# A change to a kernel

A Trainium2 kernel in raw Bass. Each change is traced through the code before it is run; then its result is given, and at the end why.

## The inputs

From the reference program:

~~~python
kernel_name = 'mk_xattn_ffn_d4_seqx_r8_194e41'
~~~

The reference program's inputs, by name, type and shape:

~~~text
x: float32 [64, 128, 128]
ctx_1024: float32 [64, 120, 128]
fside_BxSxS2_0: float32 [64, 128, 120]
mask_Bx1xSxS2_ik1: int32 [64, 1, 128, 120]
mask_BxSxS2_bk1: bool [64, 128, 120]
L0_xattn_Wq: float32 [128, 128]
L0_xattn_bq: float32 [128]
L0_xattn_Wk: float32 [128, 128]
L0_xattn_bk: float32 [128]
L0_xattn_Wv: float32 [128, 128]
L0_xattn_bv: float32 [128]
L0_xattn_Wo: float32 [128, 128]
L0_xattn_bo: float32 [128]
L0_xattn_distance_scaling: float32 []
L0_ffn_weight: float32 [128, 128]
L1_xattn_W_q: float32 [128, 128]
L1_xattn_b_q: float32 [128]
L1_xattn_W_k: float32 [128, 128]
L1_xattn_b_k: float32 [128]
L1_xattn_W_v: float32 [128, 128]
L1_xattn_b_v: float32 [128]
L1_xattn_W_o: float32 [128, 128]
L1_xattn_b_o: float32 [128]
L1_ffn_w1: float32 [512, 128]
L1_ffn_conv_w: float32 [512, 1, 3]
L1_ffn_conv_b: float32 [512]
L1_ffn_w2: float32 [128, 512]
L2_xattn_Wq: float32 [128, 128]
L2_xattn_Wk: float32 [128, 128]
L2_xattn_Wv: float32 [128, 128]
L2_xattn_Wo: float32 [128, 128]
L2_xattn_bo: float32 [128]
L2_ffn_W1: float32 [8, 128, 512]
L2_ffn_b1: float32 [8, 512]
L2_ffn_W2: float32 [8, 512, 128]
L2_ffn_b2: float32 [8, 128]
L3_xattn_Wq: float32 [128, 128]
L3_xattn_bq: float32 [128]
L3_xattn_Wk: float32 [128, 128]
L3_xattn_bk: float32 [128]
L3_xattn_Wv: float32 [128, 128]
L3_xattn_bv: float32 [128]
L3_ffn_ln1_weight: float32 [128]
L3_ffn_ln1_bias: float32 [128]
L3_ffn_ln2_weight: float32 [128]
L3_ffn_ln2_bias: float32 [128]
L3_ffn_qkv_weight: float32 [256, 128]
L3_ffn_proj_weight: float32 [128, 128]
L3_ffn_router_weight: float32 [128, 8]
L3_ffn_moe_w1: float32 [8, 128, 512]
L3_ffn_moe_w2: float32 [8, 512, 128]
~~~

## The kernel

This version passes the check below. Parts that the changes do not touch are left out, as marked.

~~~python
from contextlib import ExitStack
import numpy as np
import concourse.bass as bass
from concourse import mybir
F32 = mybir.dt.float32
BF16 = mybir.dt.bfloat16
F16 = mybir.dt.float16
I32 = mybir.dt.int32
U32 = mybir.dt.uint32
U8 = mybir.dt.uint8
ALU = mybir.AluOpType
ACT = mybir.ActivationFunctionType
AX = mybir.AxisListType
P = 128
NB = 64
NC = 120
NH = 16
DH = P // NH
HG = 4
NG = NH // HG
# ... lines 21 to 29 left out
NIN, NOUT = 4, 4
NQ = 4
QB = NB // NQ
# ... lines 33 to 40 left out
def build(nc, d, out):
    with ExitStack() as ctx:
        def sb(name, shape, dt=F32):
            return ctx.enter_context(nc.sbuf_tensor(name, shape, dt))
# ... lines 45 to 51 left out
        ident, hada, onesf = cpack[:, 0:P], cpack[:, P:2 * P], cpack[:, 2 * P:3 * P]
        groupmask, inmask = cpack[:, 3 * P:3 * P + NG], cpack[:, 3 * P + NG:3 * P + NG + HG]
        descend = cpack[:, 3 * P + NG + HG:3 * P + NG + HG + NE]
        behind = cpack[:, 3 * P + NG + HG + NE:3 * P + NG + HG + NE + 2]
        first_slot = cpack[:, 3 * P + NG + HG + NE + 2:3 * P + NG + HG + 2 * NE + 2]
        expert_no = cpack[:, 3 * P + NG + HG + 2 * NE + 2:3 * P + NG + HG + 3 * NE + 2]
        token_row = cpack[:, 3 * P + NG + HG + 3 * NE + 2:]
        identb = sb("identb", [P, P], BF16)
        causal4 = sb("causal4", [P, 2, 4, P], BF16)
# ... lines 61 to 67 stand in the diff
        rows = sb("rows", [P, 2, P])
        stats = sb("stats", [P, NB, 6])
        rstd = sb("rstd", [P, NB])
        nmr = sb("nmr", [P, NB])
        t1 = sb("t1", [P, NB])
# ... lines 73 to 82 stand in the diff
        vpad = sb("vpad", [P, 2, HG, P])
        negmax = sb("negmax", [P, 2, NH])
        mparts = sb("mparts", [P, 2, P], BF16)
# ... lines 86 to 92 stand in the diff
        workb = ffb[:, 0, :].rearrange("p (a n) -> p a n", a=4)
        qT = ffb[:, 1, :].rearrange("p (a n) -> p a n", a=4)
        ff_flat = ffb[:, :, :].rearrange("p a n -> p (a n)")
        dist4 = ff_flat[:, 0:24 * NC].rearrange("p (b c n) -> p b c n", b=2, c=4)
        mask4_raw = ff_flat[:, 0:16 * NC].bitcast(I32).rearrange("p (b c n) -> p b c n", b=2, c=4)
        mask4_u8 = ff_flat[:, 0:4 * NC].bitcast(U8).rearrange("p (b c n) -> p b c n", b=2, c=4)
        mask4 = ff_flat[:, 16 * NC:24 * NC].rearrange("p (b c n) -> p b c n", b=2, c=4)
# ... lines 100 to 122 left out
        hid = ex[:, :, :].rearrange("p a (c n) -> p a c n", c=FC)
        ra, rb, rc_, rd = (work[:, k, :].rearrange("p (s e) -> p s e", e=NE) for k in range(4))
        selbf = workb[:, 0, :]
        ps = ctx.enter_context(nc.psum_tensor("ps", [P, 8, 512], F32))
# ... lines 127 to 134 stand in the diff
        b_dram = nc.dram_tensor("b_dram", [NB, P, 3 * NC], BF16, kind="Internal").ap()
        slots = nc.dram_tensor("slots", [NE * CAP, ROW], F32, kind="Internal").ap()
        z = nc.dram_tensor("z", [NZ, P], F32, kind="Internal").ap()
# ... lines 138 to 144 stand in the diff
        S = {n: ctx.enter_context(nc.semaphore(n)) for n in names}
        ATT = [0, 1, 2, 3, 4]
        USES = {n: ATT for n in names}
        USES.update({n: [0, 1, 2, 3] for n in ("xn_ready", "xbo_ready", "ctx_in0", "ctx_in1")})
        USES.update({n: [0, 1, 3] for n in ("bias_ready",)})
# ... lines 150 to 155 stand in the diff
        USES.update({n: [10, 11] for n in ("f_mm", "f_q", "f_qT", "f_qTs", "f_out", "f_nrm", "f_o")})
        USES.update({n: [11] for n in ("f_act", "f_scale")})
        def nth(name, s, i, k=1, n=1):
            return (USES[name].index(s) * NB + i) * n + k
        def nth_dma(name, s, t):
            return 16 * (USES[name].index(s) * (NB // 2) + t + 1)
        def bc(ap, n):
            return ap.unsqueeze(1).to_broadcast([ap.shape[0], n, ap.shape[1]])
        def bl(ap, n):
            return ap.unsqueeze(2).to_broadcast([ap.shape[0], ap.shape[1], n])
        def high(ap):
            return ap.bitcast(BF16).rearrange("p (n two) -> p n two", two=2)[:, :, 1]
        def item(I, k):
            t, j = I
            return t + (j + k) // 2, (j + k) % 2
        def num(I):
            return 2 * I[0] + I[1]
        def at(tensor, i):
            if isinstance(i, int):
                return tensor[:, i, :]
            return tensor[:, bass.ds(i, 1), :].rearrange("p a n -> p (a n)")
# ... lines 177 to 198 left out
        def _(sp):
            sp.dma_start(cpack[:], d["cpack"]).then_inc(S["consts_in"], 16)
            sp.dma_start(h_all[:, 32:42, :], d["bpack"]).then_inc(S["consts_in"], 16)
            sp.dma_start(h_all[:, 42:42 + HG, :], d["selpack"]).then_inc(S["consts_in"], 16)
# ... lines 203 to 214 left out
            sp.dma_start(ex[0:3, 1, 0:FF], d["convb"].to_broadcast([3, FF])).then_inc(S["weights_in"], 16)
            sp.dma_start(b1c[:], d["b1c"]).then_inc(S["weights_in"], 16)
            sp.dma_start(b2c[:], d["b2c"]).then_inc(S["weights_in"], 16)
            for c in range(4):
                part = slice(c * NB // 4, (c + 1) * NB // 4)
                sp.dma_start(logs[:, part, :], d["dist"][part].rearrange("b q k -> q b k")
                             ).then_inc(S[f"dist_in{c}"], 16)
            sp.dma_start(w1_sb[:], d["L2_W1"].rearrange("e p f -> p e f")).then_inc(S["moe_w_in"], 16)
            for e in range(NE):
                sp.dma_start(w2_sb[:, e, :, :],
                             d["L2_W2"][e].rearrange("(c p) n -> p c n", p=P)).then_inc(S["moe_w_in"], 16)
# ... lines 226 to 232 stand in the diff
                    for r in range(4):
                        sp.dma_start(raw[32 * r:32 * r + 32, j, :, :],
                                     src[bass.ds(num(I), 1)].rearrange("a (c i) k -> i (a c) k", c=4)
                                     ).then_inc(S[f"bias_in{j}"], 16)
                if s == 4:
                    for c in range(2):
                        sp.dma_start(xn[c * NB:(c + 1) * NB, j, :],
                                     u_dram[:, bass.ds(2 * num(I) + c, 1), :].rearrange("s a n -> s (a n)")
                                     ).then_inc(S[f"u_in{j}"], 16)
            def attention(s):
                if s:
                    sp.wait_ge(S["stage_go"], GO[s])
                sp.dma_start(wm[:], d["wm"][s].rearrange("m p n -> p m n")).then_inc(S["stage_w_in"], 16)
                sp.dma_start(rows[:], d["rows"][s].unsqueeze(0).to_broadcast([P, 2, P])).then_inc(S["stage_w_in"], 16)
# ... lines 247 to 250 left out
                def bias_out(I):
                    t, j = I
                    sp.wait_ge(S["bias3_ready"], nth("bias3_ready", s, num(I)))
                    sp.sem_inc(S["sp_step"], 1)
                    sp.dma_start(b_dram[bass.ds(num(I), 1)].rearrange("a q n -> (a q) n"),
                                 bparts[:, j, :, :].rearrange("p m n -> p (m n)")).then_inc(S[f"b_out{j}"], 16)
                def bias_back(I, used):
                    t, j = I
                    if used:
                        sp.wait_ge(S["b_ready"], nth("b_ready", s, num(I) - 2))
                        sp.sem_inc(S["sp_step"], 1)
                    sp.wait_ge(S[f"b_out{j}"], nth_dma("b_out0", s, t))
                    for r in range(4):
                        sp.dma_start(dist4[32 * r:32 * r + 32, j, :, :],
                                     b_dram[bass.ds(num(I), 1)].rearrange("a (c i) n -> i (a c) n", c=4)
                                     ).then_inc(S[f"b4_in{j}"], 16)
                if s == 0:
                    bias_out((0, 0))
                    bias_out((0, 1))
                    bias_back((0, 0), False)
                    bias_out((1, 0))
# ... lines 272 to 278 stand in the diff
                    sp.sem_inc(S["sp_step"], 1)
                    att_loads(s, item(I, 2))
                reload((0, 0))
                def body(I, has):
                    if has(3):
                        reload(item(I, 1))
# ... lines 285 to 291 left out
                def store_y(I):
                    sp.wait_ge(S["x_done"], nth("x_done", s, num(I)))
                    sp.sem_inc(S["sp_step"], 1)
# ... lines 295 to 313 left out
            sp.dma_start(rows[:], d["rows"][5].unsqueeze(0).to_broadcast([P, 2, P])).then_inc(S["stage_w_in"], 16)
# ... lines 315 to 319 left out
            for j in range(2):
                sp.wait_ge(S[f"y_out{j}"], 2 * nth_dma("y_out0", 4, NB // 2 - 1))
            sp.dma_start(rows[:], d["rows"][6].unsqueeze(0).to_broadcast([P, 2, P])).then_inc(S["stage_w_in"], 16)
# ... lines 323 to 346 left out
        def _(pe):
# ... lines 348 to 351 left out
            def attention(s):
                nk = nkeys(s)
                def bias4(j, part=0):
# ... lines 355 to 358 left out
                    return causal4[:, 0 if s == 2 else 1, :, 0:nk]
                def turn(I, first=False):
                    t, j = I
                    i = num(I)
                    if not first:
                        pe.wait_ge(S["q_ready"], nth("q_ready", s, i - 1))
# ... lines 365 to 383 stand in the diff
                    t, j = I
                    pe.matmul(v_ps[0:nk, :], kv_src(j), wm[:, 2, :], start=True, stop=True
                              ).then_inc(S["vproj_ready"], 1)
                def scores_by_query(I, first, half):
                    t, j = I
                    i = num(I)
                    if half == 0:
                        pe.wait_ge(S["q_ready"], nth("q_ready", s, i))
                        pe.wait_ge(S["k_ready"], nth("k_ready", s, i))
                        if s in (1, 3):
                            pe.wait_ge(S["bias_ready"], nth("bias_ready", s, i))
                        if s == 0:
                            pe.wait_ge(S[f"b4_in{j}"], 4 * nth_dma("b4_in0", s, t))
                    if half or not first:
                        pe.wait_ge(S["max_ready"], nth("max_ready", s, i, 2 * half, NG))
                    pe.sem_inc(S["pe_step"], 1)
                    for m in range(4):
                        for c in range(2):
                            of = slice((2 * half + c) * 32, (2 * half + c) * 32 + 32)
                            pe.matmul(a_ps[c][32 * m:32 * m + 32, 0:HG * nk], identb[of, of], bc(bias4(j)[of, m, :], HG),
                                      start=True, stop=False, skip_group_check=True)
                    for c in range(2):
                        g = 2 * half + c
                        of = slice(g * 32, g * 32 + 32)
                        pe.matmul(a_ps[c][:, 0:HG * nk], high(qs[of, j, :]), high(kblk[of, j, 0:HG * nk]),
                                  start=False, stop=True, skip_group_check=True).then_inc(S["a_ready"], 1)
                def turn_max(I):
                    t, j = I
                    pe.wait_ge(S["mparts_ready"], nth("mparts_ready", s, num(I), 2, 2))
                    pe.transpose(mT_ps, mparts[:, j, :], identb[:]).then_inc(S["mT_out"], 1)
                def bank(g):
                    return b_ps[g // 2][0:nk, (g % 2) * 512:(g % 2) * 512 + 512]
                def scores_by_key(I, first):
                    t, j = I
                    i = num(I)
                    if not first:
                        pe.wait_ge(S["e_ready"], nth("e_ready", s, i - 1, 2, 2))
                    parts = 3 if s == 0 else 1
                    for part in range(parts):
                        for m in range(4):
                            for g in range(NG):
                                of = slice(g * 32, g * 32 + 32)
# ... lines 426 to 432 stand in the diff
                            pe.matmul(bank(g)[:, k * P:(k + 1) * P], kblk[of, j, k * nk:(k + 1) * nk], qs[of, j, :],
                                      start=False, stop=False, skip_group_check=True)
                def less_max(I):
                    t, j = I
                    pe.wait_ge(S["mT_ready"], nth("mT_ready", s, num(I)))
                    for k in range(HG):
                        for g in range(NG):
                            of = slice(g * 32, g * 32 + 32)
# ... lines 441 to 505 stand in the diff
            def wait4(name, s, t, j, back_by=0):
                pe.wait_ge(S[name], nth(name, s, 4 * t + j - back_by))
            def hadamard_ffn():
                def four(name, I, k=3):
                    pe.wait_ge(S[name], nth(name, 10, 4 * num(I) + k))
                def turn(I, used):
                    if used:
                        four("f_xT", item(I, -1))
                    for k in range(4):
                        four("f_nrm", I, k)
                        pe.transpose(ps[:, 0, k * P:(k + 1) * P], nrm4[:, I[1], k, :], ident).then_inc(S["f_T"], 1)
# ... lines 517 to 549 left out
            def conv_ffn():
                def turn(I, used):
                    for k in range(2):
                        pair("f_xn", I, k)
                        if used and not k:
                            pair("f_xT", item(I, -1))
                        pe.transpose(ps[:, 6, k * P:(k + 1) * P], xn[:, 2 * I[1] + k, :], ident
                                     ).then_inc(S["f_T"], 1)
                def conv(I, used):
                    for k in range(2):
# ... lines 560 to 564 left out
                        for tap in range(3):
                            mm = pe.matmul(ps[:, j, :], xqT[:, j, tap:tap + P], wconv[:, tap, :],
                                           start=False, stop=tap == 2)
                        mm.then_inc(S["f_mm"], 1)
                def turn_hidden(I, used):
                    for k in range(2):
# ... lines 571 to 573 left out
                        for c in range(FC):
                            mm = pe.transpose(ps[:, 4, 256 * k + 64 * c:256 * k + 64 * c + 64].bitcast(BF16),
                                              workb[:, 2 * I[1] + k, c * P:(c + 1) * P], identb[:])
                        mm.then_inc(S["f_qT"], 1)
                def down(I, used):
                    for k in range(2):
# ... lines 580 to 582 left out
                        for c in range(FC):
                            mm = pe.matmul(ps[:, 5, k * P:(k + 1) * P], qT[:, 2 * I[1] + k, c * P:(c + 1) * P],
                                           w2q[:, c, :], start=c == 0, stop=c == FC - 1)
                        mm.then_inc(S["f_out"], 1)
# ... lines 587 to 597 left out
            def expert_ffn():
                def turn(t, bank):
                    for j in range(4):
                        wait4("f_xn", 12, t, j)
                        if bank is None:
                            wait4("f_xT", 12, t, j, 4)
                        elif not j:
                            wait4("f_xT", 12, t, 3, 4)
                        o = ps[:, j, 0:P] if bank is None else ps[:, bank, j * P:(j + 1) * P]
                        pe.transpose(o, xn[:, j, :], ident).then_inc(S["f_T"], 1)
# ... lines 608 to 626 left out
                def down(u):
# ... lines 628 to 630 left out
                    for c in range(FC):
                        pe.wait_ge(S["f_gelu"], u * FC + c + 1)
                        mm = pe.matmul(ps[:, 4 + u % 2, :], w2_sb[:, e, c, :], hid[:, u % 2, c, :],
                                       start=c == 0, stop=c == FC - 1)
                    mm.then_inc(S["f_down"], 1)
# ... lines 636 to 648 left out
            def moe():
                for c in range(NQ):
                    logits(c)
                    of = ps[:, 4 + c % 2, :]
# ... lines 653 to 658 left out
                def turn(g):
                    pe.wait_ge(S[f"slot_in{g % NIN}"], 16 * (g // NIN + 1))
                    if g >= 2:
                        pe.wait_ge(S["m_xg"], g - 1)
                    for j in range(4):
                        mm = pe.transpose(ps[:, 6 + g % 2, j * P:(j + 1) * P], slot_in[:, g % NIN, j, 0:P], ident)
                    mm.then_inc(S["m_T"], 1)
# ... lines 666 to 672 left out
                def down(g):
# ... lines 674 to 677 left out
                    for r in range(4):
                        for c in range(FC):
                            mm = pe.matmul(ps[:, 4 + g % 2, r * P:(r + 1) * P], hid[:, g % 2, c, r * P:(r + 1) * P],
                                           w2_sb[:, e, c, :], start=c == 0, stop=c == FC - 1)
                    mm.then_inc(S["f_down"], 1)
# ... lines 683 to 691 left out
            def logits(c):
                if c >= 2:
                    pe.wait_ge(S["routed"], c - 1)
                for t in range(c * QB // 4, (c + 1) * QB // 4):
                    for j in range(4):
                        wait4("f_xn", 13, t, j)
                        wait4("f_xT", 13, t, j, 4)
                        pe.transpose(ps[:, j, 0:P], at(xT_all, 4 * t + j), ident).then_inc(S["f_T"], 1)
# ... lines 700 to 714 left out
        def _(act):
# ... lines 716 to 718 left out
            def attention(s):
                nk = nkeys(s)
# ... lines 721 to 728 stand in the diff
                    act.activation(qs[:, j, :], front[:, 0:P], ACT.Identity, bias=qbias[:, s:s + 1],
                                   scale=QSCALE[s]).then_inc(S["q_ready"], 1)
                def copy_max(I):
# ... lines 732 to 737 stand in the diff
                    act.activation(ex[0:nk, j, c * 1024:(c + 1) * 1024], b_ps[c][0:nk, :], ACT.Exp
                                   ).then_inc(S["e_ready"], 1)
                def norm_in(I, wait=True):
# ... lines 741 to 743 left out
                    if wait:
                        act.wait_ge(S["T_ready"], nth("T_ready", s, num(I) - 2))
                    act.activation(xn[:, j, :], at(x, num(I)), ACT.Identity, bias=col(nmr, num(I)),
                                   scale=col(rstd, num(I))).then_inc(S["xn_ready"], 1)
                def body(I, has):
                    if has(1):
# ... lines 750 to 759 stand in the diff
                norm_in((0, 0), False)
                norm_in((0, 1), False)
# ... lines 762 to 766 left out
            def turned(s, dst):
                def f(t):
                    for j in range(4):
                        act.wait_ge(S["f_T"], nth("f_T", s, 4 * t + j))
                        act.copy(dst(t, j), ps[:, j, 0:P]).then_inc(S["f_xT"], 1)
                return f
            def hadamard_ffn():
                def four(name, I, k=3):
                    act.wait_ge(S[name], nth(name, 10, 4 * num(I) + k))
                def body(I, has):
# ... lines 777 to 784 left out
                    if has(2):
                        far = item(I, 2)
# ... lines 787 to 789 left out
                        for k in range(4):
                            act.copy(nT4[:, far[1], k, :], ps[:, 0, k * P:(k + 1) * P]).then_inc(S["f_xT"], 1)
# ... lines 792 to 800 left out
            def conv_ffn():
# ... lines 802 to 810 left out
                def body(I, has):
                    if has(3):
                        norm(item(I, 3), has(1))
                    if has(1):
                        nxt = item(I, 1)
# ... lines 816 to 828 left out
                    if has(2):
                        far = item(I, 2)
# ... lines 831 to 838 left out
            def expert_ffn():
                act.wait_ge(S["stage_go"], GO[12])
                act.wait_ge(S["cleared"], 32)
                copy = turned(12, lambda t, j: at(xT_all, 4 * t + j))
                with act.Fori(0, NB // 8) as t:
                    copy(t)
                for u in range(2 * NE):
# ... lines 846 to 851 left out
                    if u < NE:
                        t = NB // 8 + u
                        act.wait_ge(S["f_T"], nth("f_T", 12, 4 * t + 3))
                        for j in range(4):
                            act.copy(at(xT_all, 4 * t + j), ps[:, 6, j * P:(j + 1) * P]).then_inc(S["f_xT"], 1)
            def hidden_in():
                def norm(dst, src, done):
                    with act.Fori(0, NB // 8) as t:
                        for j in range(8):
                            i = 8 * t + j
                            act.activation(at(dst, i), at(src, i), ACT.Identity, bias=col(nmr, i),
                                           scale=col(rstd, i)).then_inc(S[done], 1)
# ... lines 864 to 868 left out
            def moe():
                copy = turned(13, lambda t, j: work[:, j, 0:P])
# ... lines 871 to 877 left out
                for c in range(NQ):
# ... lines 879 to 882 left out
                    first, last = c * QB // 4, (c + 1) * QB // 4
# ... lines 884 to 924 left out
        def _(dve):
            chain = [0]
            def link(ins):
                chain[0] += 1
                ins.then_inc(S["dve_step"], 1)
                dve.wait_ge(S["dve_step"], chain[0])
            class Loop:
# ... lines 932 to 934 left out
                def turn(self, t):
                    self.t, self.k = t, 0
# ... lines 937 to 975 left out
            dve.tensor_copy(causal4[:].rearrange("p a c n -> p (a c) n"), h_all[:, 32:40, :])
            dve.tensor_copy(trib[:], h_all[:, 40, :])
# ... lines 978 to 987 stand in the diff
            link(dve.scalar_tensor_tensor(dscale[:], dscale[:], -1.0, dscale[:], ALU.mult, ALU.min))
            for c in range(2):
# ... lines 990 to 1021 left out
            def attention(s):
                nk = nkeys(s)
                def keys(I):
                    t, j = I
                    dve.wait_ge(S["proj_ready"], nth("proj_ready", s, num(I)))
                    dve.wait_ge(S["q_ready"], nth("q_ready", s, num(I)))
                    dve.scalar_tensor_tensor(
                        kblk[:, j, 0:HG * nk].rearrange("p (a n) -> p a n", a=HG), bc(front[:, P:P + nk], HG),
                        cols[:, 2 * s + 1:2 * s + 2], bl(inmask, nk), ALU.add, ALU.mult
                    ).then_inc(S["k_ready"], 1)
# ... lines 1032 to 1042 stand in the diff
                    i = num(I)
                    for g in groups:
                        dve.wait_ge(S["a_ready"], nth("a_ready", s, i, g + 1, NG))
                        dve.tensor_reduce(negmax[:, j, HG * g:HG * g + HG],
                                          a_ps[g % 2][:, 0:HG * nk].rearrange("p (a n) -> p a n", a=HG),
                                          AX.X, ALU.max, negate=True).then_inc(S["max_ready"], 1)
                def max_parts(I):
                    t, j = I
                    i = num(I)
                    dve.wait_ge(S["max_ready"], nth("max_ready", s, i, NG, NG))
# ... lines 1053 to 1055 left out
                    if s == 3:
                        dve.tensor_scalar(hi, whole, -MASKED / 2, None, ALU.min).then_inc(S["mparts_ready"], 1)
                        dve.wait_ge(S["mparts_ready"], nth("mparts_ready", s, i, 1, 2))
                        dve.scalar_tensor_tensor(low, whole, -MASKED / 2, hi, ALU.min, ALU.subtract
                                                 ).then_inc(S["mparts_ready"], 1)
                    else:
                        dve.tensor_copy(hi, whole).then_inc(S["mparts_ready"], 1)
                        dve.wait_ge(S["mparts_ready"], nth("mparts_ready", s, i, 1, 2))
                        dve.tensor_tensor(low, whole, hi, ALU.subtract).then_inc(S["mparts_ready"], 1)
# ... lines 1065 to 1091 stand in the diff
                    i = num(I)
                    if s < 4:
                        dve.wait_ge(S["x_done"], nth("x_done", s, i))
# ... lines 1095 to 1106 stand in the diff
                        if s == 4 and has(-4):
# ... lines 1108 to 1119 stand in the diff
                if s < 4:
                    chain[0] += NB
                    dve.wait_ge(S["dve_step"], chain[0])
# ... lines 1123 to 1180 left out
            def conv_ffn():
# ... lines 1182 to 1211 left out
                def add_out(I):
                    j = 2 * I[1]
                    for k in range(2):
# ... lines 1215 to 1217 left out
                        dve.scalar_tensor_tensor(at(x, i), ps[:, 5, k * P:(k + 1) * P], sc[:, j + k, 3:4],
                                                 at(x, i), ALU.mult, ALU.add).then_inc(S["f_o"], 1)
# ... lines 1220 to 1232 left out
            def expert_ffn():
                def norm(t):
                    for j in range(4):
                        dve.wait_ge(S["f_T"], nth("f_T", 12, 4 * t + j - 4))
                        normalise(xn[:, j, :], 4 * t + j).then_inc(S["f_xn"], 1)
                L = Loop(NB // 4, 8)
                def add_back(t):
# ... lines 1240 to 1245 left out
                    dve.sem_inc(S["f_back"], 4)
# ... lines 1247 to 1285 left out
            def moe():
# ... lines 1287 to 1391 left out
                for g in range(NGR):
# ... lines 1393 to 1396 left out
                    dve.tensor_tensor(y_out[:, g % NOUT, :, :], ps[:, 4 + g % 2, :].rearrange("p (a n) -> p a n", a=4),
                                      bl(pick_c[:, g % NOUT, 1, :], P), ALU.mult).then_inc(S["m_y"], 1)
# ... lines 1399 to 1427 left out
        def _(pool):
            def settled():
                pool.sem_inc(S["pool_step"], 1)
            def attention(s):
                nk = nkeys(s)
                def bias(I, used):
# ... lines 1434 to 1437 left out
                    if s == 0:
                        if used:
                            pool.wait_ge(S[f"b_out{j}"], nth_dma("b_out0", s, t - 1))
                        pool.wait_ge(S["bln_ready"], nth("bln_ready", s, i))
                        settled()
                        pool.tensor_tensor(biasf[:, j, :], at(logs, i), dscale[:, 0:1].to_broadcast([P, NC]), ALU.mult
                                           ).then_inc(S["biasf_ready"], 1)
                        pool.wait_ge(S["biasf_ready"], nth("biasf_ready", s, i))
                        settled()
                        pool.tensor_copy(bparts[:, j, 0, :], biasf[:, j, :]).then_inc(S["bias_ready"], 1)
                        pool.wait_ge(S["bias_ready"], nth("bias_ready", s, i))
                        pool.tensor_tensor(biasf[:, j, :], biasf[:, j, :], bparts[:, j, 0, :], ALU.subtract
                                           ).then_inc(S["bleft_ready"], 1)
                        pool.wait_ge(S["bleft_ready"], nth("bleft_ready", s, i))
                        settled()
                        pool.tensor_copy(bparts[:, j, 1, :], biasf[:, j, :]).then_inc(S["bias2_ready"], 1)
                        pool.wait_ge(S["bias2_ready"], nth("bias2_ready", s, i))
                        pool.tensor_tensor(bparts[:, j, 2, :], biasf[:, j, :], bparts[:, j, 1, :], ALU.subtract
                                           ).then_inc(S["bias3_ready"], 1)
                        return
                    if used:
                        pool.wait_ge(S["b_ready"], nth("b_ready", s, i - 2))
                    pool.wait_ge(S[f"bias_in{j}"], 4 * nth_dma("bias_in0", s, t))
                    raw = mask4_raw if s == 1 else mask4_u8
                    settled()
                    pool.tensor_scalar(mask4[:, j, :, :].rearrange("p c n -> p (c n)"),
                                       raw[:, j, :, :].rearrange("p c n -> p (c n)"), 0.0, MASKED, ALU.is_equal, ALU.mult
                                       ).then_inc(S["bias_ready"], 1)
                def add_bo(I):
                    i = num(I)
                    if s < 3:
                        pool.wait_ge(S["xn_ready"], nth("xn_ready", s, i))
                        pool.tensor_tensor(at(x, i), at(x, i), rows[:, 1, :], ALU.add).then_inc(S["xbo_ready"], 1)
# ... lines 1471 to 1483 left out
            def expert_back():
                for half in range(2):
                    pool.wait_ge(S["f_acc"], NE * (half + 1))
                    with pool.Fori(half * NB // 8, (half + 1) * NB // 8) as t:
                        for j in range(4):
                            pool.wait_ge(S["f_back"], 4 * t + j + 1)
                            settled()
                            pool.tensor_copy(work[:, j, 0:P], at(h_all, 4 * t + j)).then_inc(S["f_cp"], 1)
# ... lines 1492 to 1515 left out
            pool.sem_inc(S["f_back"], 4)
# ... lines 1517 to 1522 left out
            pool.sem_inc(S["ffn2_done"], 1)
# ... lines 1524 to 1527 left out
def kernel(**inputs):
# ... lines 1529 to 1557 left out
    moe_q, moe_k, moe_v = qkv[r + (h % 2) * DH + e], qkv[r + 2 * DH + e], qkv[r + 3 * DH + e]
    z = np.zeros((P, P), f)
    wm = np.stack([np.stack([w.T for w in ws]) for ws in (
        [a["L0_xattn_W" + c] for c in "qkvo"],
        [a["L1_xattn_W_" + c] for c in "qkvo"],
        [a["L2_xattn_W" + c] for c in "qkvo"],
# ... lines 1564 to 1577 stand in the diff
        "L0_w": a["L0_ffn_weight"], "w1T": a["L1_ffn_w1"].T,
        "w2T": a["L1_ffn_w2"].T.reshape(FC, P, P).transpose(1, 0, 2),
# ... lines 1580 to 1592 left out
~~~

## The check

Each version is built for the chip and then run in the instruction-level simulator with its race detector on. The run must end, and the outputs must be finite and agree with the reference within bounds. A version can fail by a data race, a semaphore race, a deadlock, NaN or inf, wrong values, a read of memory that it has not written, or a refusal by the build. The simulator fills memory that was never written with NaN and refuses most reads of bytes that still belong to an earlier tile.

## Change 1, to the kernel above

~~~diff
--- before.py
+++ after.py
@@ -61,7 +61,6 @@
         trib = sb("trib", [P, P], BF16)
         onesb = sb("onesb", [P, P], BF16)
         selb = sb("selb", [P, HG, P], BF16)
-        onesp = sb("onesp", [P, HG, HG * DH])
         wm = sb("wm", [P, 4, P])
         cols = sb("cols", [P, 10])
         qbias = sb("qbias", [P, 5])
@@ -73,10 +72,10 @@
         t2 = sb("t2", [P, NB])
         dscale = sb("dscale", [P, 1])
         xn = sb("xn", [P, 4, P])
-        ctx_sb = sb("ctx_sb", [NC, 2, P])
+        ctxT = sb("ctxT", [P, 2, NC])
         biasf = sb("biasf", [P, 2, NC])
         bparts = sb("bparts", [P, 2, 3, NC], BF16)
-        xcT = sb("xcT", [P, 2, 2 * P])
+        xcT = sb("xcT", [P, 2, P])
         qk = sb("qk", [P, 4, FF])
         qs = qk[:, 0:2, 0:P]
         kblk = qk[:, 2:4, :]
@@ -86,7 +85,9 @@
         mT = sb("mT", [P, 2, P], BF16)
         ex = sb("ex", [P, 2, NH * P])
         ffb = sb("ffb", [P, 2, NH * P], BF16)
-        rec = sb("rec", [P, 2, P])
+        rec = sb("rec", [P, 2, NH])
+        pv_sb = qk[:, 0:2, P:3 * P]
+        o_sb = qk[:, 0:2, 3 * P:4 * P]
         oT = sb("oT", [P, 2, P])
         y_sb = sb("y_sb", [P, 2, P])
         work = qk[:, :, :]
@@ -127,8 +128,9 @@
         a_ps = [ps[:, 0, :], ps[:, 1, :]]
         b_ps = [ps[:, 2:4, :].rearrange("p a n -> p (a n)"), ps[:, 4:6, :].rearrange("p a n -> p (a n)")]
         front, back = ps[:, 6, :], ps[:, 7, :]
-        mT_ps = ps[:, 0, 0:64].bitcast(BF16)
-        num_ps, den_ps, v_ps = (back[:, k * P:(k + 1) * P] for k in range(3))
+        mT_ps = ps[:, 7, P:P + 64].bitcast(BF16)
+        v_ps = front[:, 2 * P:3 * P]
+        pv_ps, oT_ps, tr_ps = back[:, 0:2 * P], back[:, 0:P], back[:, 2 * P:4 * P]
         o_ps = front[:, 3 * P:4 * P]
         u_dram = nc.dram_tensor("u_dram", [NB, P, P], F32, kind="Internal").ap()
         y_dram = nc.dram_tensor("y_dram", [NB, P, P], F32, kind="Internal").ap()
@@ -138,7 +140,7 @@
         names = """consts_in weights_in stage_w_in u_out ctx_in0 ctx_in1 bias_in0 bias_in1 pe_step b_out0 b_out1 b4_in0 b4_in1 u_in0 u_in1
             y_out0 y_out1 y_in0 y_in1 y_in2 y_in3 moe_w_in out_done stage_go sq_in sq_out dve_step setup_dve setup_pe
             xn_ready T_ready xcT_ready proj_ready vproj_ready vpad_ready q_ready k_ready bln_ready
-            biasf_ready bias_ready bleft_ready bias2_ready bias3_ready a_ready max_ready mparts_ready mT_out mT_ready b_ready e_ready pv_ready rec_ready eps_ready
+            biasf_ready bias_ready bleft_ready bias2_ready bias3_ready a_ready max_ready mparts_ready mT_out mT_ready b_ready e_ready pv_ready pvs_ready tr_ready oT_out oT_ready rec_ready eps_ready
             o_ready wo_ready xbo_ready x_done
             f_nrm f_o f_scale q0_step scaled qx_step qh_step f_xn f_T f_xT f_mm f_q f_qT f_qTs f_out f_act f_up f_gelu f_down f_acc f_cp f_back f_backT
             f_lg f_copied h_ready un_ready hn_ready hn_scaled u_made y_added x_added x_in0 x_in1 dist_in0 dist_in1 dist_in2 dist_in3 blank_ready cleared dealt slot_in0 slot_in1 slot_in2 slot_in3 z_out0 z_out1 z_out2 z_out3 z_in0 z_in1 z_in2 z_in3 m_T m_xg m_pick m_y routed x_final h_scaled tiny_ready pool_step route_dve route_pe route_act ffn2_done sp_step""".split()
@@ -150,6 +152,7 @@
         USES.update({n: [1, 3] for n in ("bias_in0", "bias_in1")})
         USES.update({n: [0] for n in ("bln_ready", "biasf_ready", "bleft_ready", "bias2_ready", "bias3_ready", "b_out0", "b4_in0")})
         USES.update({n: [3] for n in ("eps_ready",)})
+        USES.update({n: [0, 1, 2, 4] for n in ("oT_out", "oT_ready", "wo_ready")})
         USES.update({n: [4] for n in ("u_in0", "u_in1", "y_out0", "y_out1")})
         USES.update({n: [10, 11, 12, 13] for n in ("f_T", "f_xT")})
         USES.update({n: [11, 12, 13] for n in ("f_xn",)})
@@ -226,7 +229,7 @@
             def att_loads(s, I):
                 t, j = I
                 if s < 4:
-                    sp.dma_start(ctx_sb[:, j, :], d["ctx"][bass.ds(num(I), 1)].rearrange("a k n -> (a k) n")
+                    sp.dma_start(ctxT[:, j, :], d["ctxT"][bass.ds(num(I), 1)].rearrange("a n k -> (a n) k")
                                  ).then_inc(S[f"ctx_in{j}"], 16)
                 if s in (1, 3):
                     raw, src = (mask4_raw, d["mask1"]) if s == 1 else (mask4_u8, d["mask3"])
@@ -272,7 +275,12 @@
                     bias_back((0, 1), False)
                 def reload(I):
                     i = num(I)
-                    sp.wait_ge(S["T_ready"], nth("T_ready", s, i))
+                    if s == 4:
+                        sp.wait_ge(S["T_ready"], nth("T_ready", s, i))
+                    else:
+                        sp.wait_ge(S["vproj_ready"], nth("vproj_ready", s, i))
+                        sp.sem_inc(S["sp_step"], 1)
+                        sp.wait_ge(S["proj_ready"], nth("proj_ready", s, i))
                     sp.sem_inc(S["sp_step"], 1)
                     if s in (1, 3):
                         sp.wait_ge(S["bias_ready"], nth("bias_ready", s, i))
@@ -365,19 +373,17 @@
                         pe.wait_ge(S["k_ready"], nth("k_ready", s, i - 1))
                     if s < 4:
                         pe.wait_ge(S["xn_ready"], nth("xn_ready", s, i))
-                        pe.wait_ge(S[f"ctx_in{j}"], nth_dma("ctx_in0", s, t))
                     else:
                         pe.wait_ge(S[f"u_in{j}"], 2 * nth_dma("u_in0", s, t))
-                    mm = pe.transpose(front[:, 0:P], xn[:, j, :], ident)
-                    if s < 4:
-                        mm = pe.transpose(front[:, P:P + NC], ctx_sb[:, j, :], ident[0:NC, 0:NC])
-                    mm.then_inc(S["T_ready"], 1)
+                    pe.transpose(front[:, 0:P], xn[:, j, :], ident).then_inc(S["T_ready"], 1)
                 def kv_src(j):
-                    return xcT[:, j, 0:P] if s == 4 else xcT[:, j, P:P + NC]
+                    return xcT[:, j, :] if s == 4 else ctxT[:, j, :]
                 def project(I):
                     t, j = I
                     pe.wait_ge(S["xcT_ready"], nth("xcT_ready", s, num(I)))
                     pe.matmul(front[:, 0:P], wm[:, 0, :], xcT[:, j, 0:P], start=True, stop=True)
+                    if s < 4:
+                        pe.wait_ge(S[f"ctx_in{j}"], nth_dma("ctx_in0", s, t))
                     pe.matmul(front[:, P:P + nk], wm[:, 1, :], kv_src(j), start=True, stop=True
                               ).then_inc(S["proj_ready"], 1)
                 def project_v(I):
@@ -426,7 +432,6 @@
                                 mine = bank(g).rearrange("p (a n) -> p a n", a=HG)[:, :, 32 * m:32 * m + 32]
                                 pe.matmul(mine, bias4(j, part)[of, m, :], bc(identb[of, of], HG),
                                           start=part == 0 and m == 0, stop=False, skip_group_check=True)
-                    turn_max(I)
                     for k in range(HG):
                         for g in range(NG):
                             of = slice(g * 32, g * 32 + 32)
@@ -441,65 +446,78 @@
                             mm = pe.matmul(bank(g)[:, k * P:(k + 1) * P], selb[of, k, 0:nk], mT[of, j, :],
                                            start=False, stop=True, skip_group_check=True)
                     mm.then_inc(S["b_ready"], 1)
-                def numerators(I):
+                def values(I):
                     t, j = I
                     pe.wait_ge(S["vpad_ready"], nth("vpad_ready", s, num(I)))
                     pe.wait_ge(S["e_ready"], nth("e_ready", s, num(I), 2, 2))
-                    for k in range(HG):
-                        for g in range(NG):
-                            of = slice(g * 32, g * 32 + 32)
-                            h = g * HG + k
-                            pe.matmul(num_ps[of, :], vpad[0:nk, j, k, of], ex[0:nk, j, h * P:(h + 1) * P],
-                                      start=k == 0, stop=k == HG - 1, skip_group_check=True)
-                def denominators(I):
-                    t, j = I
-                    for k in range(HG):
-                        for g in range(NG):
-                            of = slice(g * 32, g * 32 + 32)
-                            h = g * HG + k
-                            mm = pe.matmul(den_ps[of, :], onesp[0:nk, k, :], ex[0:nk, j, h * P:(h + 1) * P],
-                                           start=False, stop=k == HG - 1, skip_group_check=True)
+                    for b in range(2):
+                        for k in range(2):
+                            for g in range(NG):
+                                of = slice(g * 32, g * 32 + 32)
+                                h = g * HG + 2 * b + k
+                                mm = pe.matmul(pv_ps[of, b * P:(b + 1) * P], vpad[0:nk, j, 2 * k + b, of],
+                                               ex[0:nk, j, h * P:(h + 1) * P], start=b == 0 and k == 0, stop=k == 1,
+                                               skip_group_check=True)
                     mm.then_inc(S["pv_ready"], 1)
+                def by_row(I):
+                    t, j = I
+                    pe.wait_ge(S["pvs_ready"], nth("pvs_ready", s, num(I)))
+                    for b in range(2):
+                        mm = pe.transpose(tr_ps[:, b * P:(b + 1) * P], pv_sb[:, j, b * P:(b + 1) * P], ident)
+                    mm.then_inc(S["tr_ready"], 1)
+                def turn_out(I):
+                    t, j = I
+                    pe.transpose(oT_ps, o_sb[:, j, :], ident).then_inc(S["oT_out"], 1)
                 def project_out(I):
                     t, j = I
-                    pe.wait_ge(S["o_ready"], nth("o_ready", s, num(I)))
-                    if s == 3:
-                        mm = pe.transpose(o_ps, oT[:, j, :], ident)
-                    else:
-                        mm = pe.matmul(o_ps, oT[:, j, :], wm[:, 3, :], start=True, stop=True)
-                    mm.then_inc(S["wo_ready"], 1)
+                    pe.wait_ge(S["oT_ready"], nth("oT_ready", s, num(I)))
+                    pe.matmul(o_ps, oT[:, j, :], wm[:, 3, :], start=True, stop=True).then_inc(S["wo_ready"], 1)
                 def body(I, has):
                     now, done, last, nxt, far = I, item(I, -2), item(I, -1), item(I, 1), item(I, 2)
                     if has(0):
                         scores_by_key(now, not has(-1))
-                        less_max(now)
+                    if has(-2):
+                        pe.wait_ge(S["o_ready"], nth("o_ready", s, num(done)))
+                        if s != 3:
+                            turn_out(done)
+                    if has(0):
+                        turn_max(now)
                     if has(1):
                         scores_by_query(nxt, False, 0)
-                    if has(-2):
+                    if has(0):
+                        less_max(now)
+                    if has(-2) and s != 3:
                         project_out(done)
-                    if has(2):
-                        turn(far)
                     if has(0):
                         pe.wait_ge(S["vpad_ready"], nth("vpad_ready", s, num(now)))
                     if has(1):
                         project_v(nxt)
+                    if has(2):
+                        turn(far)
                     if has(-1):
-                        numerators(last)
+                        if has(-2) and s != 3:
+                            pe.wait_ge(S["oT_ready"], nth("oT_ready", s, num(done)))
+                        values(last)
                     if has(1):
                         scores_by_query(nxt, False, 1)
+                    if has(2):
+                        if has(-2) and s != 3:
+                            pe.wait_ge(S["x_done"], nth("x_done", s, num(done)))
+                        pe.wait_ge(S["vpad_ready"], nth("vpad_ready", s, num(nxt)))
+                        project(far)
                     if has(-1):
-                        denominators(last)
-                    if has(2):
-                        if has(-2):
-                            pe.wait_ge(S["x_done"], nth("x_done", s, num(done)))
-                        project(far)
+                        by_row(last)
                 pe.wait_ge(S["stage_go"], GO[s])
                 pe.wait_ge(S["stage_w_in"], W_IN[s])
                 turn((0, 0), True)
+                pe.wait_ge(S["xcT_ready"], nth("xcT_ready", s, 0))
+                if s < 4:
+                    pe.wait_ge(S["ctx_in0"], nth_dma("ctx_in0", s, 0))
+                project_v((0, 0))
                 project((0, 0))
-                project_v((0, 0))
                 scores_by_query((0, 0), True, 0)
                 scores_by_query((0, 0), True, 1)
+                pe.wait_ge(S["vpad_ready"], nth("vpad_ready", s, 0))
                 turn((0, 1))
                 project((0, 1))
                 steps(pe, body)
@@ -721,8 +739,7 @@
                 def copy_turned(I):
                     t, j = I
                     act.wait_ge(S["T_ready"], nth("T_ready", s, num(I)))
-                    w = P if s == 4 else P + NC
-                    act.copy(xcT[:, j, 0:w], front[:, 0:w]).then_inc(S["xcT_ready"], 1)
+                    act.copy(xcT[:, j, :], front[:, 0:P]).then_inc(S["xcT_ready"], 1)
                 def scale_q(I):
                     t, j = I
                     act.wait_ge(S["proj_ready"], nth("proj_ready", s, num(I)))
@@ -732,6 +749,14 @@
                     t, j = I
                     act.wait_ge(S["mT_out"], nth("mT_out", s, num(I)))
                     act.copy(mT[:, j, :], mT_ps).then_inc(S["mT_ready"], 1)
+                def copy_out(I):
+                    t, j = I
+                    act.wait_ge(S["oT_out"], nth("oT_out", s, num(I)))
+                    act.copy(oT[:, j, :], oT_ps).then_inc(S["oT_ready"], 1)
+                def copy_values(I):
+                    t, j = I
+                    act.wait_ge(S["pv_ready"], nth("pv_ready", s, num(I)))
+                    act.copy(pv_sb[:, j, :], pv_ps).then_inc(S["pvs_ready"], 1)
                 def exps(I, c):
                     t, j = I
                     act.wait_ge(S["b_ready"], nth("b_ready", s, num(I)))
@@ -750,10 +775,16 @@
                         scale_q(item(I, 1))
                     if has(0):
                         copy_max(I)
+                    if has(-2) and s != 3:
+                        copy_out(item(I, -2))
+                    if has(0):
                         exps(I, 0)
-                        exps(I, 1)
                     if has(2):
                         copy_turned(item(I, 2))
+                    if has(0):
+                        exps(I, 1)
+                    if has(-1):
+                        copy_values(item(I, -1))
                     if has(3):
                         norm_in(item(I, 3))
                 act.wait_ge(S["stage_go"], GO[s])
@@ -978,10 +1009,10 @@
             dve.tensor_copy(onesb[:], h_all[:, 41, :])
             dve.tensor_copy(selb[:], h_all[:, 42:42 + HG, :])
             dve.memset(mparts[:], 0.0)
-            link(dve.memset(onesp[:], 0.0))
-            for k in range(HG):
-                dve.memset(onesp[:, k, k * DH:(k + 1) * DH], 1.0)
-            dve.memset(vpad[:], 0.0)
+            link(dve.memset(vpad[:], 0.0))
+            for k in range(2):
+                dve.memset(vpad[:, :, 2 * k:2 * k + 2, :].rearrange("p j b (c n) -> p j (b c) n", n=HG * DH)
+                           [:, :, :, 16 * k + DH:16 * k + DH + 1], 1.0)
             dve.memset(xqT[:], 0.0)
             for s in range(5):
                 dve.tensor_scalar(qbias[:, s:s + 1], cols[:, 2 * s:2 * s + 1], QSCALE[s], None, ALU.mult)
@@ -1032,11 +1063,10 @@
                 def values_in(I):
                     t, j = I
                     dve.wait_ge(S["vproj_ready"], nth("vproj_ready", s, num(I)))
-                    by_head = "p (c k e) -> p k c e", {"c": NG, "k": HG}
                     own = vpad[0:nk, j, :, :].rearrange("p k n -> p (k n)")
-                    own = bass.AP(own.tensor, own.offset, [own.ap[0], [P + DH, HG], [HG * DH, NG], [1, DH]])
-                    dve.tensor_tensor(own, v_ps[0:nk, :].rearrange(by_head[0], **by_head[1]),
-                                      rows[0:nk, 0, :].rearrange(by_head[0], **by_head[1]), ALU.add
+                    own = bass.AP(own.tensor, own.offset, [own.ap[0], [2 * P + 2 * DH, 2], [HG * DH, 2 * NG], [1, DH]])
+                    dve.tensor_tensor(own, v_ps[0:nk, :].rearrange("p (k m e) -> p k m e", k=2, e=DH),
+                                      rows[0:nk, 0, :].rearrange("p (k m e) -> p k m e", k=2, e=DH), ALU.add
                                       ).then_inc(S["vpad_ready"], 1)
                 def maxima(I, groups):
                     t, j = I
@@ -1065,27 +1095,33 @@
                 def divide(I):
                     t, j = I
                     i = num(I)
-                    dve.wait_ge(S["pv_ready"], nth("pv_ready", s, i))
-                    den = den_ps
+                    dve.wait_ge(S["tr_ready"], nth("tr_ready", s, i))
+                    by_head = tr_ps.rearrange("p (h e) -> p h e", e=2 * DH)
+                    den = by_head[:, :, DH]
                     if s == 3:
-                        dve.tensor_scalar(rec[:, j, :], den_ps, 1e-6, None, ALU.add).then_inc(S["eps_ready"], 1)
+                        dve.tensor_scalar(rec[:, j, :], den, 1e-6, None, ALU.add).then_inc(S["eps_ready"], 1)
                         dve.wait_ge(S["eps_ready"], nth("eps_ready", s, i))
                         den = rec[:, j, :]
                     dve.reciprocal(rec[:, j, :], den).then_inc(S["rec_ready"], 1)
                     dve.wait_ge(S["rec_ready"], nth("rec_ready", s, i))
-                    dve.tensor_tensor(oT[:, j, :], num_ps, rec[:, j, :], ALU.mult).then_inc(S["o_ready"], 1)
+                    dve.tensor_tensor(o_sb[:, j, :].rearrange("p (h e) -> p h e", e=DH), by_head[:, :, 0:DH],
+                                      bl(rec[:, j, :], DH), ALU.mult).then_inc(S["o_ready"], 1)
                 def add_out(I, has):
                     t, j = I
                     i = num(I)
+                    if s == 3:
+                        dve.wait_ge(S["o_ready"], nth("o_ready", s, i))
+                        dve.tensor_tensor(at(x, i), o_sb[:, j, :], at(x, i), ALU.add).then_inc(S["x_done"], 1)
+                        return
                     if has(2):
                         dve.wait_ge(S["xcT_ready"], nth("xcT_ready", s, i + 4))
-                    if s < 4:
-                        dve.wait_ge(S["wo_ready"], nth("wo_ready", s, i))
-                        if s < 3:
-                            dve.wait_ge(S["xbo_ready"], nth("xbo_ready", s, i))
+                    elif has(1):
+                        dve.wait_ge(S["vproj_ready"], nth("vproj_ready", s, i + 3))
+                    dve.wait_ge(S["wo_ready"], nth("wo_ready", s, i))
+                    if s < 3:
+                        dve.wait_ge(S["xbo_ready"], nth("xbo_ready", s, i))
                         ins = dve.tensor_tensor(at(x, i), o_ps, at(x, i), ALU.add)
                     else:
-                        dve.wait_ge(S["wo_ready"], nth("wo_ready", s, i))
                         ins = dve.tensor_copy(y_sb[:, j, :], o_ps)
                     ins.then_inc(S["x_done"], 1)
                 def new_stats(I):
@@ -1095,12 +1131,10 @@
                         bn(i).then_inc(S["dve_step"], 1)
                 def body(I, has):
                     done, nxt = item(I, -2), item(I, 1)
+                    if has(-2):
+                        divide(done)
                     if has(1):
                         keys(nxt)
-                    if has(-2):
-                        divide(done)
-                    if has(0):
-                        values_in(I)
                     if has(1):
                         maxima(nxt, (0, 1))
                     if has(-2):
@@ -1108,12 +1142,19 @@
                             dve.wait_ge(S[f"y_out{done[1]}"], 2 * nth_dma("y_out0", 4, done[0] - 1))
                         add_out(done, has)
                     if has(1):
+                        if has(2):
+                            dve.wait_ge(S["xcT_ready"], nth("xcT_ready", s, num(I) + 2))
+                        if has(-1):
+                            dve.wait_ge(S["pv_ready"], nth("pv_ready", s, num(I) - 1))
+                        values_in(nxt)
+                    if has(-2):
+                        new_stats(done)
+                    if has(1):
                         maxima(nxt, (2, 3))
                         max_parts(nxt)
-                    if has(-2):
-                        new_stats(done)
                 dve.wait_ge(S["stage_w_in"], W_IN[s])
                 keys((0, 0))
+                values_in((0, 0))
                 maxima((0, 0), range(NG))
                 max_parts((0, 0))
                 steps(dve, body)
@@ -1564,14 +1605,21 @@
         [a["L3_xattn_W" + c] for c in "qkv"] + [z],
         [moe_q, moe_k, moe_v, a["L3_ffn_proj_weight"]])])
     zr = np.zeros(P, f)
+    pos = np.arange(P)
+    slot, lane = pos // DH, pos % DH
+    by_slot = (slot % HG // 2 * 8 + slot // HG * 2 + slot % 2) * DH + lane
+    by_value = (slot // NG % 2 * 8 + slot % NG * 2 + slot // 8) * DH + lane
+    wm[:, 0:2] = wm[:, 0:2][:, :, :, by_slot]
+    wm[:, 2] = wm[:, 2][:, :, by_value]
     cols = np.stack([a["L0_xattn_bq"], a["L0_xattn_bk"], a["L1_xattn_b_q"], a["L1_xattn_b_k"], zr, zr,
-                     a["L3_xattn_bq"], a["L3_xattn_bk"], zr, zr], axis=1)
+                     a["L3_xattn_bq"], a["L3_xattn_bk"], zr, zr], axis=1)[by_slot]
     rows = np.stack([np.stack(v) for v in (
         [a["L0_xattn_bv"], a["L0_xattn_bo"]], [a["L1_xattn_b_v"], a["L1_xattn_b_o"]],
         [zr, a["L2_xattn_bo"]], [a["L3_xattn_bv"], zr], [zr, zr],
         [a["L3_ffn_ln1_weight"], a["L3_ffn_ln1_bias"]], [a["L3_ffn_ln2_weight"], a["L3_ffn_ln2_bias"]])])
+    rows[0:5, 0] = rows[0:5, 0][:, by_value]
     arrays = {
-        "x": a["x"], "ctx": a["ctx_1024"], "dist": a["fside_BxSxS2_0"],
+        "x": a["x"], "ctxT": a["ctx_1024"].transpose(0, 2, 1), "dist": a["fside_BxSxS2_0"],
         "mask1": a["mask_Bx1xSxS2_ik1"].reshape(NB, P, NC), "mask3": a["mask_BxSxS2_bk1"],
         "cpack": cpack, "bpack": bpack, "selpack": selpack, "wm": wm, "cols": cols, "rows": rows,
         "dscale": a["L0_xattn_distance_scaling"].reshape(1, 1), "router": a["L3_ffn_router_weight"],
~~~

### Trace

1. The hunks in order.
 - `onesp` goes. `ctx_sb` becomes `ctxT` [P,2,NC], `xcT` narrows to [P,2,P] and `rec` to [P,2,NH].
 - `pv_sb` and `o_sb` are views of `qk[:, 0:2, P:4P]`.
 - PSUM: `mT_ps` moves from bank 0 to bank 7 cols 128-191, and `v_ps` to bank 6 cols 256-383. `pv_ps` is bank 7 cols 0-255, `oT_ps` 0-127, `tr_ps` 256-511.
 - Semaphores `pvs_ready tr_ready oT_out oT_ready` are added. `oT_out`, `oT_ready` and `wo_ready` get the stage list [0,1,2,4].
 - SP loads context transposed, and `reload` waits on `vproj_ready` and `proj_ready`.
 - PE: `values`, `by_row` and `turn_out` replace numerators and denominators, and the body is reordered.
 - ACT gains `copy_out` and `copy_values`.
 - DVE: ones go into `vpad`; `values_in`, `divide`, `add_out` and the body order change.
 - The host permutes `wm`, `cols` and `rows`.

2. Space and overlap. SBUF use only shrinks. `qs` holds columns 0-127 of rows 0-1 of `qk` and `kblk` rows 2-3, while `pv_sb` holds 128-383 and `o_sb` 384-511, so these are disjoint. The semaphore list grows by four to roughly 140, under the 256 on the core, of which some are reserved.

3. Does the head permutation hold? Take slot h = g*4+2b+k. `by_slot` gives `slot % HG // 2` = b, `slot // HG` = g, `slot % 2` = k, so natural head H = 8b+2g+k. `values` uses this same h for `ex`, multiplied by `vpad[0:nk, j, 2 * k + b, of]`. `values_in` writes at k*(2P+16) + m*32 + e; m = 4b+g puts that in block 2k+b at column 32g+16k+e. The value column there is (8k+4b+g)*8+e, and `by_value` gives b = `slot // NG % 2`, g = `slot % NG`, k = `slot // 8`, hence H again. After `by_row`, column b*128+32g+16k is head block 8b+2g+k of 16 columns, so `o_sb` is in natural order and the unpermuted `wm[:, 3]` fits. Stage 3's direct add fits too. `wm` is [stage, which, in, out], so permuting its last axis is right; `cols` and `rows[0:5, 0]` agree.

4. Denominators. The ones memset writes column 16k+8 of each 32-column group in blocks 2k and 2k+1. `own` writes only 16k..16k+7, so the ones survive every stage. Row 32g+16k+8 of `pv_ps` is therefore the exp sum, and `den = by_head[:, :, DH]` reads it. The zeroing memset is linked before the ones. All 128 rows of `pv_ps` are written, including zero rows, so the transpose meets no unwritten bytes.

5. Accumulation bits in bank 7. For each g the b=0,k=0 matmul has `start` true, and by the Trainium skill's PSUM page it clears the bits of that bank and quadrant. Then b=0,k=1 adds; b=1,k=0 finds clear bits and overwrites; b=1,k=1 adds. The other bank 7 writers are transposes that complete before or after the group, never inside it. Correct sums.

6. Bank 7 over a middle trip, i=10. DVE `divide(8)` reads `tr_ps`; PE waits `o_ready(8)` before `turn_out(8)` and `turn_max(10)`. Could `turn_max` write while ACT reads `oT_ps`? ACT runs `copy_max(10)` first, waiting `mT_out(10)`, which follows both PE writes; `copy_out(8)` comes after. PE's next write there, `values(9)`, is behind `mT_ready(10)` in `less_max` and behind `oT_ready(8)`. `copy_values(9)` waits `pv_ready(9)`, and `by_row(9)` waits `pvs_ready(9)`. In trip 1 there is no `done`; `values(0)` still follows `mT_ready(1)`. In stage 3 `copy_out` is absent while the `o_ready` wait stays. Every pair is ordered.

7. Bank 6 in the same trip. `keys(11)` and `scale_q(11)` finish before `scores_by_query(11, 0)` passes its `q_ready` and `k_ready` waits. Then PE writes `project_out(8)`, `project_v(11)` and `turn(12)`. ACT `copy_turned(12)` reads after `T_ready(12)`. DVE `add_out(8)` waits `xcT_ready`, index i+4 = 12, so no PE write or ACT read remains. `values_in(11)` waits the same. `project(12)` then waits `x_done(8)`, `vpad_ready(11)` and `xcT_ready(12)`.
 Tail: at trip 62 `has(2)` is false, so `add_out(60)` waits `vproj_ready(63)`, the last bank 6 write of that trip. At trips 63 to 65 the next `project_out` waits behind an `o_ready` whose `divide` follows the earlier `add_out` on DVE's strict FIFO. Start: `turn((0,1))` follows `q_ready`, `k_ready` and `vpad_ready(0)`.

8. Buffer reuse. `values_in(11)` overwrites the `vpad` slot read by `values(9)`. Slots alternate, 11 and 9 share parity, and the wait is `pv_ready` at num(I)-1 = 9. `pv_sb` of 9 was last read by `by_row(7)`, earlier on PE than `values(9)`. `o_sb` of 8 was last read by `turn_out(6)`, before `by_row(8)`, which `divide(8)` waits on through `tr_ready`. `ctxT` slot for item 13 is loaded after `vproj_ready(11)` and `proj_ready(11)`, both readers. In stage 3 `add_out` waits `o_ready` for its same-engine read, which is the wait that the Vector engine page's DRAIN warning calls for.

9. Is there a waiting cycle in trip 10? DVE `divide(8)` needs `tr_ready(8)` from PE trip 9. PE's `turn_max(10)` needs `mparts` from DVE trip 9. DVE's `maxima(11,(0,1))` needs PE's half 0, already past. `add_out(8)` needs `copy_turned(12)`, which follows `exps(10,0)`, which needs `less_max(10)`; that needs only `copy_max`. `values(9)` needs `exps(9)` and `copy_out(8)`. `values_in(11)` then gets `pv_ready(9)`, and PE half 1 needs only maxima 0 and 1. `by_row(9)` needs `copy_values(9)` after `exps(10,1)`, all issued. No cycle among these engines.

10. SP's later wait. `reload(11)` in trip 10 loads item 13, needed by PE `project(13)` in trip 11, so there is time. For stage 0, items 0 and 1 have biases returned before the loop. PE trip 0 needs only item 1's bias to reach `project_v(1)`, which releases `reload(1)`. The remaining SP body lines are left out; nothing printed closes a loop.

11. Operands. `divide` has one PSUM input per instruction; the strided fp32 reads are element aligned. `values_in` keeps partition plus three dims. The new PE operands are fp32 throughout `values` and `by_row`. `oT_out` and `oT_ready` increments and waits are all skipped in stage 3, matching the new USES entry.

12. Forecast: a pass. The riskiest new access is `mT_ps` sharing columns 128-191 with `pv_ps` in bank 7. It is closed by `o_ready` before `turn_max`, `mT_ready` in `less_max`, and `oT_ready` before `values(last)`. Residual doubt lies in the left-out aliases and SP lines.

Verdict before the run: it passes the check (chance of passing: 82 in 100).

### Result

The version passed the check. It also gave the right result on a Trainium2 chip.

## Why change 1 passed

A near version failed with a data race:

~~~text
RaceCondition: Single-core race (core 0)
WRITE(ctxT) without proper synchronization with prior op READ(ctxT) which is PE instruction #7, but this WRITE is only synchronized with PE instructions through #5. The current op is SDMA packets on HWDGE queue of SP (qSPDynamicHW) engines 0,1,2,3,4,5,6,7,8,9,10,11,12,13,14,15 (#44 on engine 0).
Prior Instruction I-1173 :  PE Matmult wait:S[ctx_in0]>=16 out=[dt.float32@ps_set+3200:[[4096, 128], [1, 120]]] in=[dt.float32@ctxT_set:[[240, 128], [1, 120]], dt.float32@wm_set+128:[[512, 128], [1, 128]]] start_tensor_calc=True stop_tensor_calc=True tile_size=(128, 128) tile_position=(0, 0)  update:S[proj_ready]++1
[cut]
~~~

From that version to this one:

~~~diff
--- before.py
+++ after.py
@@ -280,4 +280,6 @@
                     else:
                         sp.wait_ge(S["vproj_ready"], nth("vproj_ready", s, i))
+                        sp.sem_inc(S["sp_step"], 1)
+                        sp.wait_ge(S["proj_ready"], nth("proj_ready", s, i))
                     sp.sem_inc(S["sp_step"], 1)
                     if s in (1, 3):
~~~

The place that could most easily break is the refill of `ctxT`. Before the change, `reload` waited on `T_ready`, and the only printed reader of `ctx_sb` was the transpose whose increment that was. Now two matmuls read the `ctxT` slot: K in `project`, counted by `proj_ready`, and V in `project_v`, counted by `vproj_ready`.

In the loop `project(far)` is issued a trip before that item's `project_v`, so `vproj_ready` covers both reads. The prologue reverses this for item 0: `project_v((0, 0))` stands before `project((0, 0))`. There `vproj_ready` leaves out the K matmul that follows.

The near version had only that wait. `reload((0, 0))` starts the load of item 2 into slot j=0. The message names this pair: the SP queue's write of `ctxT` against PE #7, a matmul reading slot 0 with `wm_set+128` and updating `S[proj_ready]`, while the write is ordered only through #5. That fits V at #5, Q at #6 and K at #7. The added `sp.wait_ge(S["proj_ready"], nth("proj_ready", s, i))` waits for the K read.

The deciding rule comes from the code and the message: the engine that issues a DMA refill must know that every matmul that reads the slot is complete, for instance by waits on increments carried by those matmuls or by later PE matmuls. Whether the near version would misread on the chip was not run.

The trace in hindsight. Step 8 decided it, naming both `reload` waits and calling them "both readers". It traced only a middle item, where `vproj_ready(11)` alone would cover both. Item 0, the one case that needs `proj_ready`, was not run by hand, and step 12 ranked the `mT_ps` overlap as riskiest instead of this refill.

Step 2 is false at "roughly 140": the printed list holds 128 names, four of them new.

Step 10 rested on left-out SP lines. The pass settles that doubt and the one about left-out aliases, as far as the check sees.

To carry over. When a change gives a double-buffered slot a second reader, check that the refill waits past both, and repeat the check for the prologue's items, where the readers may be issued in the opposite order to the loop.
